# A change to a kernel

A Trainium2 kernel in raw Bass for eight cores. Each change is traced through the code before it is run; then its result is given, and at the end why.

## The inputs

From the reference program:

~~~python
kernel_name = 'mk_sandwich_d1_jaxref_r8_7ac624'
~~~

The reference program's inputs, by name, type and shape, before any split over the cores:

~~~text
L0_attn_hidden_states: float32 [4, 256, 512]
L0_attn_Wq: float32 [4096, 512]
L0_attn_Wk_down: float32 [256, 512]
L0_attn_Wv_down: float32 [256, 512]
L0_attn_Wk_up: float32 [1024, 256]
L0_attn_Wv_up: float32 [1024, 256]
L0_attn_Wo: float32 [512, 4096]
L0_ffn_gate_w: float32 [16, 512]
L0_ffn_w_gate_up: float32 [16, 256, 512]
L0_ffn_w_down: float32 [16, 512, 128]
L0_ffn_shared_w_gate_up: float32 [1024, 512]
L0_ffn_shared_w_down: float32 [512, 512]
~~~

## The kernel

This version passes the check below. Parts that the changes do not touch are left out, as marked.

~~~python
from contextlib import ExitStack
import concourse.bass as bass
from concourse import mybir
ALU = mybir.AluOpType
ACT = mybir.ActivationFunctionType
AX_X = mybir.AxisListType.X
F32 = mybir.dt.float32
F32R = mybir.dt.float32r
P = 128
EPS = 1e-5
MASKED = -1e30
N_CORES = 8
B, S, HID = 4, 256, 512
OWN, BLOCK = 128, 64
CH = HID // P
NG, HPG, D = 8, 4, 128
LAT = 64
UPC = 2
KT = S // P
EARLY, LATE = slice(0, P), slice(P, P + S)
NE, INTER, SHARED = 16, 128, 512
N_SHARED_PAIRS = SHARED // INTER // 2
PAIRS = N_SHARED_PAIRS + NE // 2
QUARTER = 512
RAW_SLOTS, CUT_SLOTS = 6, 5
PROJECTED = [((), ())] * 2 + [((i,), (i,)) for i in range(NG - 4)] + [((NG - 4,), (NG - 4, NG - 3)), ((NG - 2,), (NG - 2,))]
def weight_stream():
    stream = [("q", 0), ("lat", 0), ("q", 1), ("k", 0), ("v", 0)]
    for i in range(NG):
        stream += [("o", j) for j in PROJECTED[i][0] + PROJECTED[i][1]]
        if i + 2 < NG:
            stream.append(("q", i + 2))
    stream += [("o", NG - 1), ("gu", 0)]
    for u in range(PAIRS):
        if u + 1 < PAIRS:
            stream.append(("gu", u + 1))
        if u >= 1:
            stream.append(("dn", u - 1))
    stream.append(("dn", PAIRS - 1))
    return list(dict.fromkeys(stream))
STREAM = weight_stream()
AT = {what: c for c, what in enumerate(STREAM)}
def quarters(c):
    return 2 if STREAM[c][0] == "dn" else 4
def pool_cuts(c, q):
    what, i = STREAM[c]
    if what == "dn":
        return q == 1 and i % 2 == 0
    return q == 3 or (what == "o" and q == 2) or (what in "kv" and q == 1)
PIECES = [(c, q) for c in range(len(STREAM)) for q in range(quarters(c))]
POOL_PIECES = [x for x in PIECES if pool_cuts(*x)]
MAIN_PIECES = [x for x in PIECES if not pool_cuts(*x)]
POOL_AT = {x: n for n, x in enumerate(POOL_PIECES)}
MAIN_AT = {x: n for n, x in enumerate(MAIN_PIECES)}
def main_pieces_to(what):
    return sum(c <= AT[what] for c, _ in MAIN_PIECES)
TO_CUT = [("q", i + 3) for i in range(NG - 3)] + [("o", NG - 3), ("o", NG - 1), ("gu", 0)]
FFN_TO_CUT = [("dn", u) for u in range(PAIRS - 2)] + [("dn", PAIRS - 1)] * 2
WARM_START, WARM_MIDDLE = 9, 21
def build_program(nc, x, mask_in, w_q, w_lat, w_k, w_v, w_o, w_gate, w_gu, w_dn, out):
    dram = {"q": w_q, "o": w_o, "gu": w_gu, "dn": w_dn, "lat": w_lat, "k": w_k, "v": w_v}
    with ExitStack() as top:
        def sem(name):
            return top.enter_context(nc.semaphore(name))
        stages = []
        def allocators(stack):
            stages.append(stack)
            def tensor(name, shape, dt=F32):
                return stack.enter_context(nc.sbuf_tensor(name, shape, dt))
            return tensor, lambda name, shape: (tensor(f"{name}_hi", shape, F32R), tensor(f"{name}_lo", shape, F32R))
        def free():
            stages.pop().close()
        def fp(t):
            return t.bitcast(F32)
        psS = top.enter_context(nc.psum_tensor("psS", [P, 2, 512], F32))
        psT = top.enter_context(nc.psum_tensor("psT", [P, 2, 512], F32))
        psO = top.enter_context(nc.psum_tensor("psO", [P, 512], F32))
        psQ = top.enter_context(nc.psum_tensor("psQ", [P, 512], F32))
        psX = top.enter_context(nc.psum_tensor("psX", [P, 512], F32))
        psW = top.enter_context(nc.psum_tensor("psW", [P, 512], F32))
# ... lines 81 to 84 left out
        bank_gu = [psS[:, 0, :], psS[:, 1, :]]
        bank_hid = [psT[:, 0, 0:2 * OWN], psT[:, 1, 0:2 * OWN]]
        bank_y = psO[:]
        bank_x1 = [psX[:, 0:2 * P], psQ[:, 0:2 * P]]
        bank_logits = psW[:, 0:NE]
        sb, cut_pair = allocators(top)
        raw = [sb(f"raw{i}", [P, 4 * QUARTER]) for i in range(RAW_SLOTS)]
        cut_hi, cut_lo = zip(*[cut_pair(f"cut{i}", [P, 4 * QUARTER]) for i in range(CUT_SLOTS)])
        ident = sb("ident", [P, P])
        zero = sb("zero", [P, 1])
        neg_half = sb("neg_half", [P, 1])
        waiter = sb("waiter", [P, 2])
        mask = sb("mask", [P, P + S])
        x_own, xn_own = sb("x_own", [P, HID]), sb("xn_own", [P, HID])
        xT_hi, xT_lo = cut_pair("xT", [P, CH, S])
        bn = sb("bn", [P, 5, 6])
        mean_var = sb("mean_var", [P, 5, 2])
        veps = sb("veps", [P, 5])
        rstd = sb("rstd", [P, 5])
# ... lines 104 to 115 left out
        sb, cut_pair = allocators(ExitStack())
        lat_hi, lat_lo = zip(*[cut_pair(f"lat{part}", [P, UPC, S]) for part in ("K", "V")])
        x_other, xn_other = sb("x_other", [P, HID]), sb("xn_other", [P, HID])
        lat = sb("lat", [P, 2 * UPC, S])
        free()
        sb, cut_pair = allocators(ExitStack())
# ... lines 122 to 129 left out
        sb, cut_pair = allocators(ExitStack())
        x1 = sb("x1", [P, HID])
        x1T = sb("x1T", [P, CH, OWN])
        y_mid = sb("y_mid", [P, HID])
        silu = sb("silu", [P, 2, 2 * INTER])
        hid = sb("hid", [P, 2, 2 * INTER])
        hid_hi, hid_lo = cut_pair("hid", [P, 2, 2 * OWN])
        free()
        x_in, xn = (x_own, x_other), (xn_own, xn_other)
        x_landed = [sem(f"x_landed{i}") for i in range(2)]
        mask_landed = sem("mask_landed")
        gate_landed = sem("gate_landed")
        first_landed = [[sem(f"first_landed{c}_{q}") for q in range(4)] for c in range(2)]
        raw_landed = [sem(f"raw_landed{i}") for i in range(RAW_SLOTS)]
        out_stored = sem("out_stored")
        const_step, consts_ready = sem("const_step"), sem("consts_ready")
        hi_done, main_cut = sem("hi_done"), sem("main_cut")
        pool_hi_done, pool_cut = sem("pool_hi_done"), sem("pool_cut")
        stat_step, veps_done, rstd_done = sem("stat_step"), sem("veps_done"), sem("rstd_done")
        normed = sem("normed")
        turn_mm, xT_hi_done, xT_lo_done = sem("turn_mm"), sem("xT_hi_done"), sem("xT_lo_done")
        lat_mm, lat_even_done, lat_odd_done = sem("lat_mm"), sem("lat_even_done"), sem("lat_odd_done")
        lat_hi_done, lat_lo_done = sem("lat_hi_done"), sem("lat_lo_done")
        k_mm, k_hi_done, k_lo_done = sem("k_mm"), sem("k_hi_done"), sem("k_lo_done")
        v_mm, v_hi_done, v_lo_done = sem("v_mm"), sem("v_hi_done"), sem("v_lo_done")
        q_mm, q_sb_done, qT_mm = sem("q_mm"), sem("q_sb_done"), sem("qT_mm")
        q_hi_done, q_lo_done = sem("q_hi_done"), sem("q_lo_done")
        score_mm, score_max, nmax_done = sem("score_mm"), sem("score_max"), sem("nmax_done")
        exp_done, rinv_done, prob_done = sem("exp_done"), sem("rinv_done"), sem("prob_done")
        pT_mm, pT_hi_done, pT_lo_done = sem("pT_mm"), sem("pT_hi_done"), sem("pT_lo_done")
        o_mm, o_hi_done, o_lo_done = sem("o_mm"), sem("o_hi_done"), sem("o_lo_done")
        w_mm = sem("w_mm")
        x1_added, x1_shifted = sem("x1_added"), sem("x1_shifted")
        x1T_done, router_mm, router_exp, router_step = sem("x1T_done"), sem("router_mm"), sem("router_exp"), sem("router_step")
        gu_mm, silu_done, hid_done = sem("gu_mm"), sem("silu_done"), sem("hid_done")
        hT_mm, hid_hi_done, hid_lo_done = sem("hT_mm"), sem("hid_hi_done"), sem("hid_lo_done")
        d_mm = sem("d_mm")
        y_centred, y_added = sem("y_centred"), sem("y_added")
        def landed(c, q):
            if c < len(first_landed):
                return first_landed[c][q], 16
            slot = c % RAW_SLOTS
            return raw_landed[slot], 16 * (c // RAW_SLOTS + (slot >= len(first_landed)))
        def used_up(c):
            what, i = STREAM[c]
            return {"q": (q_mm, i + 1), "lat": (lat_mm, 4), "k": (k_mm, NG), "v": (v_mm, 4), "o": (w_mm, i + 1),
                    "gu": (gu_mm, i + 1), "dn": (d_mm, i + 1)}[what]
        def is_cut(c, q):
            return (pool_cut, POOL_AT[c, q] + 1) if pool_cuts(c, q) else (main_cut, MAIN_AT[c, q] + 1)
        def piece(slots, ring, c, q):
            return slots[c % ring][:, q * QUARTER:(q + 1) * QUARTER]
        def lat_view(bank, e):
            return bank[LAT * e:LAT * e + LAT, 0:S].rearrange("p (t c r) -> p r c t", c=4, r=2)
        X0, X1, A, R, Y = range(5)
        STAT_STEPS = 2
        block = top.enter_context(nc.Block())
        @block.sync
        def _(sp):
            def chunk(c):
                before = c - RAW_SLOTS
                if before >= 0:
                    sp.wait_ge(main_cut, sum(k <= before for k, _ in MAIN_PIECES))
                    sp.wait_ge(pool_cut, sum(k <= before for k, _ in POOL_PIECES))
                what, i = STREAM[c]
                cols = quarters(c) * QUARTER
                slot = c % RAW_SLOTS
                sp.dma_start(raw[slot][:, 0:cols], dram[what][i]).then_inc(raw_landed[slot], 16)
            sp.dma_start(x_in[0][:], x[0:P]).then_inc(x_landed[0], 16)
            for c in range(len(first_landed)):
                for q in range(4):
                    at = slice(q * QUARTER, (q + 1) * QUARTER)
                    sp.dma_start(raw[c][:, at], dram[STREAM[c][0]][0][:, at]).then_inc(first_landed[c][q], 16)
                    if c == 0 and q == 0:
                        sp.dma_start(x_in[1][:], x[P:2 * P]).then_inc(x_landed[1], 16)
            for c in range(len(first_landed), len(STREAM)):
                chunk(c)
                if c == AT["v", 0]:
                    sp.dma_start(mask[:], mask_in).then_inc(mask_landed, 16)
                if c == RAW_SLOTS:
                    sp.dma_start(w_g[:], w_gate.rearrange("p (c e) -> p c e", c=CH)).then_inc(gate_landed, 16)
            sp.wait_ge(y_added, 1)
            sp.dma_start(out[:, 0:HID // 2], xn[0][:, 0:HID // 2]).then_inc(out_stored, 16)
            sp.wait_ge(out_stored, 32)
        @block.gpsimd
        def _(pool):
            nc.gpsimd.memset(ident[:], 0.0).then_inc(const_step, 1)
            nc.gpsimd.memset(neg_half[:], -0.5).then_inc(const_step, 1)
            nc.gpsimd.memset(zero[:], 0.0).then_inc(const_step, 1)
            pool.wait_ge(const_step, 3)
            nc.gpsimd.affine_select(out=ident[:], in_=ident[:], compare_op=ALU.not_equal, fill=1.0, base=0,
                                    pattern=[[-1, P]], channel_multiplier=1).then_inc(consts_ready, 1)
            def deviation(row):
                pool.wait_ge(veps_done, row + 1)
                nc.gpsimd.tensor_tensor(rstd[:, row:row + 1], veps[:, row:row + 1], neg_half[:],
                                        ALU.pow).then_inc(rstd_done, 1)
            def cut(n):
                c, q = POOL_PIECES[n]
                src, hi, lo = piece(raw, RAW_SLOTS, c, q), piece(cut_hi, CUT_SLOTS, c, q), piece(cut_lo, CUT_SLOTS, c, q)
                pool.wait_ge(*landed(c, q))
                if c >= CUT_SLOTS:
                    pool.wait_ge(*used_up(c - CUT_SLOTS))
                nc.gpsimd.tensor_tensor(hi, src, zero[:].to_broadcast([P, QUARTER]), ALU.add).then_inc(pool_hi_done, 1)
                pool.wait_ge(pool_hi_done, n + 1)
                nc.gpsimd.tensor_tensor(lo, src, fp(hi), ALU.subtract).then_inc(pool_cut, 1)
            deviation(X0)
            deviation(X1)
            done = 0
            for n, (c, _) in enumerate(POOL_PIECES):
                if c > AT["gu", 1] and done == 0:
                    deviation(A)
                    deviation(R)
                    done = 1
                cut(n)
            deviation(Y)
        @block.tensor
        def _(pe):
            def three(dst, hi_l, lo_l, hi_r, lo_r, start, stop):
                nc.tensor.matmul(dst, hi_l, hi_r, start=start, stop=False)
                nc.tensor.matmul(dst, hi_l, lo_r, start=False, stop=False)
                return nc.tensor.matmul(dst, lo_l, hi_r, start=False, stop=stop)
            def three_each(dst, pairs, low_ready, start, stop):
                for n, (hi_l, _, (hi_r, lo_r)) in enumerate(pairs):
                    nc.tensor.matmul(dst, hi_l, hi_r, start=start and n == 0, stop=False)
                    nc.tensor.matmul(dst, hi_l, lo_r, start=False, stop=False)
                pe.wait_ge(*low_ready)
                for n, (_, lo_l, (hi_r, _)) in enumerate(pairs):
                    mm = nc.tensor.matmul(dst, lo_l, hi_r, start=False, stop=stop and n == len(pairs) - 1)
                return mm
            def weights(c, cols):
                pe.wait_ge(*is_cut(c, cols.start // QUARTER))
                return cut_hi[c % CUT_SLOTS][:, cols], cut_lo[c % CUT_SLOTS][:, cols]
            def keep_warm(n):
                for _ in range(n):
                    nc.tensor.matmul(psX[:, 0:P], ident[:], ident[:], start=True, stop=True)
            def turn_x(t):
                for c in range(CH):
                    if t == 0 and c % 2 == 0:
                        pe.wait_ge(normed, 1 + c // 2)
                    if t == 1 and c == 0:
                        pe.wait_ge(normed, 3)
                    mm = nc.tensor.transpose(bank_x[t][:, c * P:(c + 1) * P], xn[t][:, c * P:(c + 1) * P], ident[:])
                mm.then_inc(turn_mm, 1)
            def queries(g, chs=range(CH)):
                if g:
                    pe.wait_ge(q_sb_done, g)
                if g in (2, 3):
                    pe.wait_ge(k_lo_done, 2 * g + 2)
                pe.wait_ge(xT_hi_done, 1)
                for c in chs:
                    term = (xT_hi[:, c, 0:OWN], xT_lo[:, c, 0:OWN],
                            weights(AT["q", g], slice(c * QUARTER, (c + 1) * QUARTER)))
                    mm = three_each(psQ[:], [term], (xT_lo_done, 1), c == 0, c == CH - 1)
                    if c == CH - 1:
                        mm.then_inc(q_mm, 1)
            def turn_queries(g):
                pe.wait_ge(q_sb_done, g + 1)
                if g:
                    pe.wait_ge(q_lo_done, g)
                for h in range(HPG):
                    mm = nc.tensor.transpose(psX[:, h * P:(h + 1) * P], q_sb[:, h * D:(h + 1) * D], ident[:])
                mm.then_inc(qT_mm, 1)
            def latents():
                pe.wait_ge(xT_lo_done, 2)
                for c, j in [(c, j) for js in ((0, 1), (2, 3)) for c in range(CH) for j in js]:
                    hi, lo = weights(AT["lat", 0], slice(c * QUARTER + j * P, c * QUARTER + (j + 1) * P))
                    mm = three(bank_lat[j][:, 0:S], hi, lo, xT_hi[:, c, :], xT_lo[:, c, :], c == 0, c == CH - 1)
                    if c == CH - 1:
                        mm.then_inc(lat_mm, 1)
            def keys(g, bank):
                for c in range(UPC):
                    at = c * NG * D + g * D
                    hi, lo = weights(AT["k", 0], slice(at, at + D))
                    nc.tensor.matmul(bank, hi, lat_hi[0][:, c, :], start=c == 0, stop=False)
                    nc.tensor.matmul(bank, lo, lat_hi[0][:, c, :], start=False, stop=False)
                pe.wait_ge(lat_lo_done, 1)
                for c in range(UPC):
                    at = c * NG * D + g * D
                    mm = nc.tensor.matmul(bank, weights(AT["k", 0], slice(at, at + D))[0], lat_lo[0][:, c, :],
                                          start=False, stop=c == UPC - 1)
                mm.then_inc(k_mm, 1)
            def early_keys(g):
                pe.wait_ge(lat_hi_done, 1)
                if g >= 2:
                    pe.wait_ge(k_lo_done, g - 1)
                keys(g, bank_k[g % 2][:, 0:S])
            def late_keys(g):
                pe.wait_ge(q_sb_done, g // 2)
                for j in range(2):
                    keys(g + j, psQ[:, j * S:(j + 1) * S])
            def values(n):
                t, half = n % 2, n // 2
                pe.wait_ge(lat_lo_done, 2)
                if n >= 2:
                    pe.wait_ge(v_lo_done, n)
                for c in range(UPC):
                    at = c * NG * D + half * QUARTER
                    mm = three(bank_v[n], lat_hi[1][:, c, t * P:(t + 1) * P], lat_lo[1][:, c, t * P:(t + 1) * P],
                               *weights(AT["v", 0], slice(at, at + QUARTER)), c == 0, c == UPC - 1)
                mm.then_inc(v_mm, 1)
# ... lines 329 to 344 left out
            def turn_probs(g):
                pe.wait_ge(prob_done, 4 * g + 4)
                if g:
                    pe.wait_ge(pT_lo_done, g)
                else:
                    pe.wait_ge(k_lo_done, 4)
                for pair in range(2):
                    to = pair * P
                    nc.tensor.transpose(psT[:, 0, to:to + P], probs[:, pair, 0:P], ident[:])
                    nc.tensor.transpose(psT[:, 0, 2 * P + to:3 * P + to], probs[:, pair, P:2 * P], ident[:])
                    mm = nc.tensor.transpose(psT[:, 1, to:to + P], probs[:, pair, 2 * P:3 * P], ident[:])
                mm.then_inc(pT_mm, 1)
# ... lines 357 to 371 left out
            def project(g, heads):
                pe.wait_ge(o_hi_done, g + 1)
                if g == 0:
                    pe.wait_ge(v_lo_done, 4)
                mm = three_each(psW[:], [(o_hi[g % 3][:, h, :], o_lo[g % 3][:, h, :],
                                          weights(AT["o", g], slice(h * QUARTER, (h + 1) * QUARTER))) for h in heads],
                                (o_lo_done, g + 1), g == 0 and 0 in heads, g == NG - 1 and HPG - 1 in heads)
                if HPG - 1 in heads:
                    mm.then_inc(w_mm, 1)
# ... lines 381 to 418 left out
            def turn_x1():
                for c in range(CH):
                    if c % 2 == 0:
                        pe.wait_ge(normed, 4 + c // 2)
                    mm = nc.tensor.transpose(bank_x1[c // 2][:, c % 2 * P:(c % 2 + 1) * P], xn[0][:, c * P:(c + 1) * P],
                                             ident[:])
                    if c % 2:
                        mm.then_inc(turn_mm, 1)
            def gate_up(u, chs):
                pe.wait_ge(xT_hi_done, 3 + chs[-1] // 2)
                if u >= 2:
                    pe.wait_ge(hid_done, u - 1)
                for cs in (chs,) if u == 0 else [(c,) for c in chs]:
                    terms = [(xT_hi[:, c, 0:OWN], xT_lo[:, c, 0:OWN],
                              weights(AT["gu", u], slice(c * QUARTER, (c + 1) * QUARTER))) for c in cs]
                    mm = three_each(bank_gu[u % 2], terms, (xT_lo_done, 3 + cs[-1] // 2), 0 in cs, CH - 1 in cs)
                if CH - 1 in chs:
                    mm.then_inc(gu_mm, 1)
            def logits():
                pe.wait_ge(x1T_done, 2)
                pe.wait_ge(gate_landed, 16)
                for c in range(CH):
                    mm = nc.tensor.matmul(bank_logits, x1T[:, c, :], w_g[:, c, :], start=c == 0, stop=c == CH - 1)
                mm.then_inc(router_mm, 1)
            def turn_hidden(u):
                pe.wait_ge(hid_done, u + 1)
                if u >= 2:
                    pe.wait_ge(hid_lo_done, u - 1)
                for j in range(2):
                    mm = nc.tensor.transpose(bank_hid[u % 2][:, j * OWN:(j + 1) * OWN],
                                             hid[:, u % 2, j * INTER:(j + 1) * INTER], ident[:])
                mm.then_inc(hT_mm, 1)
            def down(u):
                pe.wait_ge(hid_hi_done, u + 1)
                ats = [slice(j * OWN, (j + 1) * OWN) for j in range(2)]
                for js in ((0, 1),) if u == PAIRS - 1 else ((0,), (1,)):
                    terms = [(hid_hi[:, u % 2, ats[j]], hid_lo[:, u % 2, ats[j]],
                              weights(AT["dn", u], slice(j * QUARTER, (j + 1) * QUARTER))) for j in js]
                    mm = three_each(bank_y, terms, (hid_lo_done, u + 1), u == 0 and 0 in js, u == PAIRS - 1 and 1 in js)
                mm.then_inc(d_mm, 1)
            turn_x1()
            gate_up(0, (0, 1))
            logits()
            gate_up(0, (2, 3))
            for u in range(PAIRS):
                if u + 1 < PAIRS:
                    gate_up(u + 1, range(CH))
                turn_hidden(u)
                if u >= 1:
                    down(u - 1)
            down(PAIRS - 1)
        @block.vector
        def _(dve):
            n_cut, n_stat = [0], [0]
            def cut(n):
                for c, q in MAIN_PIECES[n_cut[0]:n_cut[0] + n]:
                    n_cut[0] += 1
                    dve.wait_ge(hi_done, n_cut[0])
                    nc.vector.tensor_tensor(piece(cut_lo, CUT_SLOTS, c, q), piece(raw, RAW_SLOTS, c, q),
                                            fp(piece(cut_hi, CUT_SLOTS, c, q)), ALU.subtract).then_inc(main_cut, 1)
            def stats(row, src):
                nc.vector.bn_stats(bn[:, row, :], src).then_inc(stat_step, 1)
                n_stat[0] += STAT_STEPS
                dve.wait_ge(stat_step, n_stat[0] - 1)
                nc.vector.bn_aggr(mean_var[:, row, :], bn[:, row, :]).then_inc(stat_step, 1)
                dve.wait_ge(stat_step, n_stat[0])
                nc.vector.tensor_scalar(veps[:, row:row + 1], mean_var[:, row, 1:2], EPS, None,
                                        ALU.add).then_inc(veps_done, 1)
            def normalise(dst, src, row, parts):
                dve.wait_ge(rstd_done, row + 1)
                for part in range(parts):
                    at = slice(part * HID // parts, (part + 1) * HID // parts)
                    nc.vector.tensor_scalar(dst[:, at], src[:, at], mean_var[:, row, 0:1], rstd[:, row:row + 1],
                                            ALU.subtract, ALU.mult).then_inc(normed, 1)
            def low(done_hi, count, dst, src, hi, done, by=1):
                dve.wait_ge(done_hi, count)
                nc.vector.tensor_tensor(dst, src, fp(hi), ALU.subtract).then_inc(done, by)
            def xT_low(t):
                at = slice(t * P, (t + 1) * P)
                low(xT_hi_done, t + 1, xT_lo[:, :, at], bank_x[t].rearrange("p (c q) -> p c q", c=CH),
                    xT_hi[:, :, at], xT_lo_done)
            def odd_latents(j):
                dve.wait_ge(lat_mm, j + 1)
                src, head = lat_view(bank_lat[j], 1), 2 * j + 1
                for r in range(2):
                    nc.vector.tensor_copy(lat[LAT * r:LAT * r + LAT, :, head * 32:head * 32 + 32],
                                          src[:, r]).then_inc(lat_odd_done, 1)
            def k_low(g):
                low(k_hi_done, g + 1, k_lo[:, g, :], bank_k[g % 2][:, 0:S], k_hi[:, g, :], k_lo_done)
            def late_k_low(g):
                at = slice(g, g + 2)
                low(k_hi_done, g + 2, k_lo[:, at, :], psQ[:].rearrange("p (g k) -> p g k", g=2), k_hi[:, at, :],
                    k_lo_done, 2)
            def v_low(n):
                at = slice(n // 2 * QUARTER, (n // 2 + 1) * QUARTER)
                low(v_hi_done, n + 1, v_lo[:, n % 2, at], bank_v[n], v_hi[:, n % 2, at], v_lo_done)
            def q_low(g):
                low(q_hi_done, g + 1, q_lo[:], psX[:].rearrange("p (h e q) -> p h e q", h=HPG, e=2)[:, :, 1, :],
                    q_hi[:], q_lo_done)
            def o_low(g):
                low(o_hi_done, g + 1, o_lo[g % 3][:].rearrange("p h (e q) -> p h e q", e=2),
                    psO[:].rearrange("p (e h q) -> p h e q", e=2, h=HPG),
                    o_hi[g % 3][:].rearrange("p h (e q) -> p h e q", e=2), o_lo_done)
            def row_max(g):
                for pair in range(2):
                    dve.wait_ge(score_mm, 2 * g + pair + 1)
                    nc.vector.memset(waiter[:, pair:pair + 1], 0.0)
                    for k, cols in enumerate((EARLY, LATE)):
                        i = 2 * pair + k
                        nc.vector.tensor_tensor_reduce(
                            out=probs[:, pair, cols], in0=psS[:, pair, cols], in1=mask[:, cols], scale=float(D) ** -0.5,
                            scalar=-3e38, op0=ALU.add, op1=ALU.max, accum_out=smax[:, i:i + 1]).then_inc(score_max, 1)
                dve.wait_ge(score_max, 4 * g + 4)
                nc.vector.tensor_scalar(nmax[:], smax[:], -1.0, None, ALU.mult).then_inc(nmax_done, 1)
            def normalise_probs(g):
                dve.wait_ge(exp_done, 4 * g + 4)
                nc.vector.reciprocal(rinv[:], rsum[:]).then_inc(rinv_done, 1)
                dve.wait_ge(rinv_done, g + 1)
                for i in range(4):
                    p = probs[:, i // 2, (EARLY, LATE)[i % 2]]
                    nc.vector.tensor_scalar(p, p, rinv[:, i:i + 1], None, ALU.mult).then_inc(prob_done, 1)
            def pT_low(g):
                low(pT_hi_done, g + 1, pT_lo[:], psT[:].rearrange("p a b -> p (a b)")[:, 0:6 * P], pT_hi[:], pT_lo_done)
            for e in range(NE):
                nc.vector.memset(rank[:, e:e + 1], float(NE - e)).then_inc(router_step, 1)
            dve.wait_ge(x_landed[0], 16)
            stats(X0, x_in[0][:])
            normalise(xn[0], x_in[0], X0, 2)
            dve.wait_ge(x_landed[1], 16)
            stats(X1, x_in[1][:])
            cut(1)
            xT_low(0)
            normalise(xn[1], x_in[1], X1, 1)
            cut(3)
            xT_low(1)
            cut(main_pieces_to(("q", 1)) - n_cut[0])
            odd_latents(0)
            odd_latents(1)
            odd_latents(2)
            odd_latents(3)
            cut(2)
            for part in range(2):
                at = slice(UPC * part, UPC * (part + 1))
                low(lat_hi_done, part + 1, lat_lo[part][:], lat[:, at, :], lat_hi[part][:], lat_lo_done)
            q_low(0)
            cut(1)
# ... lines 565 to 567 left out
            row_max(0)
            k_low(1)
            cut(2)
            normalise_probs(0)
            k_low(2)
            k_low(3)
            v_low(0)
            v_low(1)
            q_low(1)
            cut(1)
            for i in range(NG):
                todo = main_pieces_to(TO_CUT[i]) - n_cut[0]
                pT_low(i)
                if i < 2:
                    late_k_low(2 * i + 4)
                if i + 1 < NG:
                    row_max(i + 1)
                cut(min(3, todo))
                if i + 1 < NG:
                    normalise_probs(i + 1)
                o_low(i)
                if i < 2:
                    v_low(i + 2)
                cut(todo - min(3, todo))
                if i + 2 < NG:
                    q_low(i + 2)
            cut(3)
            n_router = [NE]
            def then(ins):
                n_router[0] += 1
                ins.then_inc(router_step, 1)
                dve.wait_ge(router_step, n_router[0])
            dve.wait_ge(w_mm, NG)
            stats(A, psW[:])
            cut(1)
            dve.wait_ge(rstd_done, A + 1)
            nc.vector.scalar_tensor_tensor(out=x1[:], in0=psW[:], scalar=rstd[:, A:A + 1], in1=x_in[0][:],
                                           op0=ALU.mult, op1=ALU.add).then_inc(x1_added, 1)
            dve.wait_ge(x1_added, 1)
            stats(R, x1[:])
            nc.vector.scalar_tensor_tensor(out=shift[:, 0:1], in0=mean_var[:, A, 0:1], scalar=-1.0,
                                           in1=rstd[:, A:A + 1], op0=ALU.mult, op1=ALU.mult).then_inc(x1_added, 1)
            normalise(xn[0], x1, R, 2)
            cut(1)
            for half in range(2):
                cs = slice(2 * half, 2 * half + 2)
                low(xT_hi_done, 3 + half, xT_lo[:, cs, 0:OWN],
                    bank_x1[half].rearrange("p (c q) -> p c q", c=2), xT_hi[:, cs, 0:OWN], xT_lo_done)
            dve.wait_ge(x1_added, 2)
            nc.vector.tensor_scalar(x1[:], x1[:], shift[:, 0:1], None, ALU.add).then_inc(x1_shifted, 1)
            cut(1)
            def route():
                dve.wait_ge(router_mm, 1)
                then(nc.vector.tensor_reduce(tmax[:], bank_logits, AX_X, ALU.max))
                then(nc.vector.tensor_scalar(gate_p[:], bank_logits, tmax[:], None, ALU.subtract))
                cut(1)
                dve.wait_ge(router_exp, 1)
                then(nc.vector.tensor_reduce(tsum[:], gate_p[:], AX_X, ALU.add))
                then(nc.vector.reciprocal(tinv[:], tsum[:]))
                then(nc.vector.tensor_scalar(gate_p[:], gate_p[:], tinv[:], None, ALU.mult))
            def choose(best, chosen, among):
                then(nc.vector.tensor_reduce(best[:], among[:], AX_X, ALU.max))
                then(nc.vector.scalar_tensor_tensor(out=chosen[:], in0=among[:], scalar=best[:], in1=rank[:],
                                                    op0=ALU.is_equal, op1=ALU.mult))
                then(nc.vector.tensor_reduce(low_rank[:], chosen[:], AX_X, ALU.max))
                then(nc.vector.tensor_scalar(chosen[:], rank[:], low_rank[:], None, ALU.is_equal))
            def combine():
                then(nc.vector.tensor_tensor(tsum[:], top1[:], top2[:], ALU.add))
                then(nc.vector.reciprocal(tinv[:], tsum[:]))
                then(nc.vector.tensor_tensor(first[:], first[:], second[:], ALU.add))
                then(nc.vector.scalar_tensor_tensor(out=comb[:], in0=first[:], scalar=tinv[:], in1=gate_p[:],
                                                    op0=ALU.mult, op1=ALU.mult))
            def hidden(u):
                dve.wait_ge(silu_done, u + 1)
                if u >= 2:
                    dve.wait_ge(hT_mm, u - 1)
                gate_up = bank_gu[u % 2]
                if u < N_SHARED_PAIRS:
                    nc.vector.tensor_tensor(hid[:, u % 2, :], silu[:, u % 2, :], gate_up[:, 2 * INTER:4 * INTER],
                                            ALU.mult).then_inc(hid_done, 1)
                    return
                for j in range(2):
                    e = 2 * (u - N_SHARED_PAIRS) + j
                    at = slice(j * INTER, (j + 1) * INTER)
                    last = nc.vector.scalar_tensor_tensor(
                        out=hid[:, u % 2, at], in0=silu[:, u % 2, at], scalar=comb[:, e:e + 1],
                        in1=gate_up[:, (2 + j) * INTER:(3 + j) * INTER], op0=ALU.mult, op1=ALU.mult)
                last.then_inc(hid_done, 1)
            def hidden_low(u):
                low(hid_hi_done, u + 1, hid_lo[:, u % 2, :], bank_hid[u % 2], hid_hi[:, u % 2, :], hid_lo_done)
            route()
            for u in range(PAIRS):
                todo = main_pieces_to(FFN_TO_CUT[u]) - n_cut[0]
                if u < PAIRS - 1:
                    hidden(u)
                ahead = todo if u >= PAIRS - 2 else (todo + 1) // 2
                cut(ahead)
                if u == PAIRS - 2:
                    hidden(u + 1)
                if u == 0:
                    choose(top1, first, gate_p)
                hidden_low(u)
                if u == N_SHARED_PAIRS - 1:
                    then(nc.vector.scalar_tensor_tensor(out=left[:], in0=first[:], scalar=-2.0, in1=gate_p[:],
                                                        op0=ALU.mult, op1=ALU.add))
                    choose(top2, second, left)
                    combine()
                    todo = ahead
                cut(todo - ahead)
            dve.wait_ge(d_mm, PAIRS)
            dve.wait_ge(x1_shifted, 1)
            stats(Y, bank_y)
            nc.vector.tensor_scalar(y_mid[:], bank_y, mean_var[:, Y, 0:1], None, ALU.subtract).then_inc(y_centred, 1)
            dve.wait_ge(y_centred, 1)
            dve.wait_ge(rstd_done, Y + 1)
            for half in range(2):
                at = slice(half * HID // 2, (half + 1) * HID // 2)
                nc.vector.scalar_tensor_tensor(out=xn[0][:, at], in0=y_mid[:, at], scalar=rstd[:, Y:Y + 1], in1=x1[:, at],
                                               op0=ALU.mult, op1=ALU.add).then_inc(y_added, 1)
        @block.scalar
        def _(act):
            n_cut = [0]
            def copy(dst, src):
                return nc.scalar.activation(dst, src, ACT.Copy)
            def cut(n):
                for c, q in MAIN_PIECES[n_cut[0]:n_cut[0] + n]:
                    n_cut[0] += 1
                    act.wait_ge(*landed(c, q))
                    if c >= CUT_SLOTS:
                        act.wait_ge(*used_up(c - CUT_SLOTS))
                    copy(piece(cut_hi, CUT_SLOTS, c, q), piece(raw, RAW_SLOTS, c, q)).then_inc(hi_done, 1)
            def high(mm, count, dst, src, done):
                act.wait_ge(mm, count)
                copy(dst, src).then_inc(done, 1)
            def xT_high(t):
                high(turn_mm, t + 1, xT_hi[:, :, t * P:(t + 1) * P], bank_x[t].rearrange("p (c q) -> p c q", c=CH),
                     xT_hi_done)
            def even_latents(j):
                act.wait_ge(lat_mm, j + 1)
                src, head = lat_view(bank_lat[j], 0), 2 * j
                for r in range(2):
                    copy(lat[LAT * r:LAT * r + LAT, :, head * 32:head * 32 + 32], src[:, r]).then_inc(lat_even_done, 1)
            def k_high(g):
                act.wait_ge(k_mm, g + 1)
                copy(k_first[:, g, :], bank_k[g % 2][:, 0:P])
                copy(k_hi[:, g, :], bank_k[g % 2][:, 0:S]).then_inc(k_hi_done, 1)
            def late_k_high(g):
                act.wait_ge(k_mm, g + 2)
                two = psQ[:].rearrange("p (g k) -> p g k", g=2)
                copy(k_first[:, g:g + 2, :], two[:, :, 0:P])
                copy(k_hi[:, g:g + 2, :], two).then_inc(k_hi_done, 2)
            def v_high(n):
                high(v_mm, n + 1, v_hi[:, n % 2, n // 2 * QUARTER:(n // 2 + 1) * QUARTER], bank_v[n], v_hi_done)
            def q_out(g):
                if g:
                    act.wait_ge(qT_mm, g)
                high(q_mm, g + 1, q_sb[:], psQ[:], q_sb_done)
            def q_high(g):
                act.wait_ge(qT_mm, g + 1)
                if g:
                    act.wait_ge(score_mm, 2 * g)
                turned = psX[:].rearrange("p (h e q) -> p h e q", h=HPG, e=2)
                copy(q_first[:], turned[:, :, 0, :])
                copy(q_hi[:], turned[:, :, 1, :]).then_inc(q_hi_done, 1)
            def exponentials(g):
                act.wait_ge(nmax_done, g + 1)
                for i in range(4):
                    p = probs[:, i // 2, (EARLY, LATE)[i % 2]]
                    nc.scalar.activation(p, p, ACT.Exp, bias=nmax[:, i:i + 1],
                                         accum_out=rsum[:, i:i + 1]).then_inc(exp_done, 1)
            def pT_high(g):
                high(pT_mm, g + 1, pT_hi[:], psT[:].rearrange("p a b -> p (a b)")[:, 0:6 * P], pT_hi_done)
            def o_high(g):
                if g >= 3:
                    act.wait_ge(w_mm, g - 2)
                high(o_mm, g + 1, o_hi[g % 3][:].rearrange("p h (e q) -> p h e q", e=2),
                     psO[:].rearrange("p (e h q) -> p h e q", e=2, h=HPG), o_hi_done)
            cut(2)
            xT_high(0)
            cut(2)
            xT_high(1)
            cut(main_pieces_to(("lat", 0)) - n_cut[0])
            q_out(0)
            cut(main_pieces_to(("q", 1)) - n_cut[0])
            even_latents(0)
            even_latents(1)
            cut(1)
            even_latents(2)
            even_latents(3)
            cut(1)
            act.wait_ge(lat_odd_done, 8)
            act.wait_ge(lat_even_done, 8)
            for part in range(2):
                copy(lat_hi[part][:], lat[:, UPC * part:UPC * (part + 1), :]).then_inc(lat_hi_done, 1)
            q_high(0)
            cut(1)
            k_high(0)
            cut(1)
            q_out(1)
            cut(2)
            k_high(1)
            exponentials(0)
            k_high(2)
            k_high(3)
            v_high(0)
            v_high(1)
            q_high(1)
            cut(1)
            for i in range(NG):
                todo = main_pieces_to(TO_CUT[i]) - n_cut[0]
                pT_high(i)
                if i < 2:
                    late_k_high(2 * i + 4)
                cut(min(3, todo))
                if i + 1 < NG:
                    exponentials(i + 1)
                o_high(i)
                if i + 2 < NG:
                    q_out(i + 2)
                if i < 2:
                    v_high(i + 2)
                cut(todo - min(3, todo))
                if i + 2 < NG:
                    q_high(i + 2)
            cut(4)
            def silu_gate(u):
                act.wait_ge(gu_mm, u + 1)
                if u >= 2:
                    act.wait_ge(hid_done, u - 1)
                nc.scalar.activation(silu[:, u % 2, :], bank_gu[u % 2][:, 0:2 * INTER], ACT.Silu).then_inc(silu_done, 1)
            def hidden_high(u):
                high(hT_mm, u + 1, hid_hi[:, u % 2, :], bank_hid[u % 2], hid_hi_done)
            cut(1)
            for half in range(2):
                high(turn_mm, 3 + half, xT_hi[:, 2 * half:2 * half + 2, 0:OWN],
                     bank_x1[half].rearrange("p (c q) -> p c q", c=2), xT_hi_done)
            for half in range(2):
                high(xT_lo_done, 3 + half, x1T[:, 2 * half:2 * half + 2, :],
                     bank_x1[half].rearrange("p (c q) -> p c q", c=2), x1T_done)
            cut(1)
            act.wait_ge(router_step, NE + 2)
            nc.scalar.activation(gate_p[:], gate_p[:], ACT.Exp).then_inc(router_exp, 1)
            cut(1)
            for u in range(PAIRS):
                todo = main_pieces_to(FFN_TO_CUT[u]) - n_cut[0]
                if u < PAIRS - 1:
                    silu_gate(u)
                ahead = todo if u >= PAIRS - 2 else (todo + 1) // 2
                cut(ahead)
                if u == PAIRS - 2:
                    silu_gate(u + 1)
                hidden_high(u)
                cut(todo - ahead)
            act.wait_ge(y_added, 2)
            act.dma_start(out[:, HID // 2:], xn[0][:, HID // 2:]).then_inc(out_stored, 16)
def owned_blocks(half):
    return (0, 3, 1, 2) if half == 0 else (1, 2, 0, 3)
def causal_mask(half):
    import numpy as np
    tokens = np.concatenate([np.arange(b * BLOCK, (b + 1) * BLOCK) for b in owned_blocks(half)])
    octets = tokens[::8] // 8
    key_at = (np.arange(NG)[:, None] * (S // 8) + octets[None, :]).reshape(S)
    early = np.where(key_at[None, 0:P] <= tokens[0:BLOCK, None], 0.0, MASKED)
    late = np.where(key_at[None, :] <= tokens[BLOCK:OWN, None], 0.0, MASKED)
    one = np.concatenate([early, late], axis=1)
    return np.concatenate([one, one], axis=0).astype(np.float32)
def kernel(L0_attn_hidden_states, L0_attn_Wq, L0_attn_Wk_down, L0_attn_Wv_down, L0_attn_Wk_up, L0_attn_Wv_up,
           L0_attn_Wo, L0_ffn_gate_w, L0_ffn_w_gate_up, L0_ffn_w_down, L0_ffn_shared_w_gate_up,
# ... lines 836 to 849 left out
    routed = np.asarray(L0_ffn_w_gate_up).reshape(NE, 2, INTER, HID)
    w_gu = np.concatenate([shared, routed], axis=0).reshape(PAIRS, 2, 2, INTER, CH, P)
    w_gu = w_gu.transpose(0, 5, 4, 2, 1, 3).reshape(PAIRS, P, CH * 4 * INTER)
    shared = np.asarray(L0_ffn_shared_w_down).reshape(HID, 2 * N_SHARED_PAIRS, INTER).transpose(1, 2, 0)
# ... lines 854 to 866 left out
    args = [nc.dram_tensor(n, a.shape, mybir.dt.from_np(a.dtype), kind="ExternalInput").ap()
            for n, a in cores[0].items()]
    args.append(nc.dram_tensor("out", (OWN, HID), F32, kind="ExternalOutput").ap())
# ... lines 870 to 878 left out
~~~

## The check

Each version is built for the chip and then run in the instruction-level simulator with its race detector on. The run must end, and the outputs must be finite and agree with the reference within bounds. A version can fail by a data race, a semaphore race, a deadlock, NaN or inf, wrong values, a read of memory that it has not written, or a refusal by the build. The simulator fills memory that was never written with NaN and refuses most reads of bytes that still belong to an earlier tile.

## Change 1, to the kernel above

~~~diff
--- before.py
+++ after.py
@@ -42,20 +42,15 @@
 AT = {what: c for c, what in enumerate(STREAM)}
 def quarters(c):
     return 2 if STREAM[c][0] == "dn" else 4
-def pool_cuts(c, q):
-    what, i = STREAM[c]
-    if what == "dn":
-        return q == 1 and i % 2 == 0
-    return q == 3 or (what == "o" and q == 2) or (what in "kv" and q == 1)
-PIECES = [(c, q) for c in range(len(STREAM)) for q in range(quarters(c))]
-POOL_PIECES = [x for x in PIECES if pool_cuts(*x)]
-MAIN_PIECES = [x for x in PIECES if not pool_cuts(*x)]
-POOL_AT = {x: n for n, x in enumerate(POOL_PIECES)}
-MAIN_AT = {x: n for n, x in enumerate(MAIN_PIECES)}
-def main_pieces_to(what):
-    return sum(c <= AT[what] for c, _ in MAIN_PIECES)
+BY_QUARTERS = 2
+def piece_quarters(c):
+    return 1 if c < BY_QUARTERS else 2
+PIECES = [(c, q) for c in range(len(STREAM)) for q in range(0, quarters(c), piece_quarters(c))]
+PIECE_AT = {(c, q + j): n for n, (c, q) in enumerate(PIECES) for j in range(piece_quarters(c))}
+def pieces_to(what):
+    return sum(c <= AT[what] for c, _ in PIECES)
 TO_CUT = [("q", i + 3) for i in range(NG - 3)] + [("o", NG - 3), ("o", NG - 1), ("gu", 0)]
-FFN_TO_CUT = [("dn", u) for u in range(PAIRS - 2)] + [("dn", PAIRS - 1)] * 2
+FFN_TO_CUT = [("gu", 3)] + [("dn", u) for u in range(1, PAIRS - 2)] + [("dn", PAIRS - 1)] * 2
 WARM_START, WARM_MIDDLE = 9, 21
 def build_program(nc, x, mask_in, w_q, w_lat, w_k, w_v, w_o, w_gate, w_gu, w_dn, out):
     dram = {"q": w_q, "o": w_o, "gu": w_gu, "dn": w_dn, "lat": w_lat, "k": w_k, "v": w_v}
@@ -91,7 +86,6 @@
         raw = [sb(f"raw{i}", [P, 4 * QUARTER]) for i in range(RAW_SLOTS)]
         cut_hi, cut_lo = zip(*[cut_pair(f"cut{i}", [P, 4 * QUARTER]) for i in range(CUT_SLOTS)])
         ident = sb("ident", [P, P])
-        zero = sb("zero", [P, 1])
         neg_half = sb("neg_half", [P, 1])
         waiter = sb("waiter", [P, 2])
         mask = sb("mask", [P, P + S])
@@ -139,12 +133,11 @@
         x_landed = [sem(f"x_landed{i}") for i in range(2)]
         mask_landed = sem("mask_landed")
         gate_landed = sem("gate_landed")
-        first_landed = [[sem(f"first_landed{c}_{q}") for q in range(4)] for c in range(2)]
+        first_landed = [[sem(f"first_landed{c}_{q}") for q in range(4)] for c in range(BY_QUARTERS)]
         raw_landed = [sem(f"raw_landed{i}") for i in range(RAW_SLOTS)]
         out_stored = sem("out_stored")
         const_step, consts_ready = sem("const_step"), sem("consts_ready")
-        hi_done, main_cut = sem("hi_done"), sem("main_cut")
-        pool_hi_done, pool_cut = sem("pool_hi_done"), sem("pool_cut")
+        hi_done, cut_done = sem("hi_done"), sem("cut_done")
         stat_step, veps_done, rstd_done = sem("stat_step"), sem("veps_done"), sem("rstd_done")
         normed = sem("normed")
         turn_mm, xT_hi_done, xT_lo_done = sem("turn_mm"), sem("xT_hi_done"), sem("xT_lo_done")
@@ -175,9 +168,9 @@
             return {"q": (q_mm, i + 1), "lat": (lat_mm, 4), "k": (k_mm, NG), "v": (v_mm, 4), "o": (w_mm, i + 1),
                     "gu": (gu_mm, i + 1), "dn": (d_mm, i + 1)}[what]
         def is_cut(c, q):
-            return (pool_cut, POOL_AT[c, q] + 1) if pool_cuts(c, q) else (main_cut, MAIN_AT[c, q] + 1)
+            return cut_done, PIECE_AT[c, q] + 1
         def piece(slots, ring, c, q):
-            return slots[c % ring][:, q * QUARTER:(q + 1) * QUARTER]
+            return slots[c % ring][:, q * QUARTER:(q + piece_quarters(c)) * QUARTER]
         def lat_view(bank, e):
             return bank[LAT * e:LAT * e + LAT, 0:S].rearrange("p (t c r) -> p r c t", c=4, r=2)
         X0, X1, A, R, Y = range(5)
@@ -188,8 +181,7 @@
             def chunk(c):
                 before = c - RAW_SLOTS
                 if before >= 0:
-                    sp.wait_ge(main_cut, sum(k <= before for k, _ in MAIN_PIECES))
-                    sp.wait_ge(pool_cut, sum(k <= before for k, _ in POOL_PIECES))
+                    sp.wait_ge(cut_done, sum(k <= before for k, _ in PIECES))
                 what, i = STREAM[c]
                 cols = quarters(c) * QUARTER
                 slot = c % RAW_SLOTS
@@ -214,33 +206,15 @@
         def _(pool):
             nc.gpsimd.memset(ident[:], 0.0).then_inc(const_step, 1)
             nc.gpsimd.memset(neg_half[:], -0.5).then_inc(const_step, 1)
-            nc.gpsimd.memset(zero[:], 0.0).then_inc(const_step, 1)
-            pool.wait_ge(const_step, 3)
+            pool.wait_ge(const_step, 2)
             nc.gpsimd.affine_select(out=ident[:], in_=ident[:], compare_op=ALU.not_equal, fill=1.0, base=0,
                                     pattern=[[-1, P]], channel_multiplier=1).then_inc(consts_ready, 1)
             def deviation(row):
                 pool.wait_ge(veps_done, row + 1)
                 nc.gpsimd.tensor_tensor(rstd[:, row:row + 1], veps[:, row:row + 1], neg_half[:],
                                         ALU.pow).then_inc(rstd_done, 1)
-            def cut(n):
-                c, q = POOL_PIECES[n]
-                src, hi, lo = piece(raw, RAW_SLOTS, c, q), piece(cut_hi, CUT_SLOTS, c, q), piece(cut_lo, CUT_SLOTS, c, q)
-                pool.wait_ge(*landed(c, q))
-                if c >= CUT_SLOTS:
-                    pool.wait_ge(*used_up(c - CUT_SLOTS))
-                nc.gpsimd.tensor_tensor(hi, src, zero[:].to_broadcast([P, QUARTER]), ALU.add).then_inc(pool_hi_done, 1)
-                pool.wait_ge(pool_hi_done, n + 1)
-                nc.gpsimd.tensor_tensor(lo, src, fp(hi), ALU.subtract).then_inc(pool_cut, 1)
-            deviation(X0)
-            deviation(X1)
-            done = 0
-            for n, (c, _) in enumerate(POOL_PIECES):
-                if c > AT["gu", 1] and done == 0:
-                    deviation(A)
-                    deviation(R)
-                    done = 1
-                cut(n)
-            deviation(Y)
+            for row in (X0, X1, A, R, Y):
+                deviation(row)
         @block.tensor
         def _(pe):
             def three(dst, hi_l, lo_l, hi_r, lo_r, start, stop):
@@ -471,11 +445,11 @@
         def _(dve):
             n_cut, n_stat = [0], [0]
             def cut(n):
-                for c, q in MAIN_PIECES[n_cut[0]:n_cut[0] + n]:
+                for c, q in PIECES[n_cut[0]:n_cut[0] + n]:
                     n_cut[0] += 1
                     dve.wait_ge(hi_done, n_cut[0])
                     nc.vector.tensor_tensor(piece(cut_lo, CUT_SLOTS, c, q), piece(raw, RAW_SLOTS, c, q),
-                                            fp(piece(cut_hi, CUT_SLOTS, c, q)), ALU.subtract).then_inc(main_cut, 1)
+                                            fp(piece(cut_hi, CUT_SLOTS, c, q)), ALU.subtract).then_inc(cut_done, 1)
             def stats(row, src):
                 nc.vector.bn_stats(bn[:, row, :], src).then_inc(stat_step, 1)
                 n_stat[0] += STAT_STEPS
@@ -551,7 +525,7 @@
             normalise(xn[1], x_in[1], X1, 1)
             cut(3)
             xT_low(1)
-            cut(main_pieces_to(("q", 1)) - n_cut[0])
+            cut(pieces_to(("q", 1)) - n_cut[0])
             odd_latents(0)
             odd_latents(1)
             odd_latents(2)
@@ -574,24 +548,23 @@
             v_low(0)
             v_low(1)
             q_low(1)
-            cut(1)
             for i in range(NG):
-                todo = main_pieces_to(TO_CUT[i]) - n_cut[0]
+                todo = pieces_to(TO_CUT[i]) - n_cut[0]
                 pT_low(i)
                 if i < 2:
                     late_k_low(2 * i + 4)
                 if i + 1 < NG:
                     row_max(i + 1)
-                cut(min(3, todo))
+                cut(min(2, todo))
                 if i + 1 < NG:
                     normalise_probs(i + 1)
                 o_low(i)
                 if i < 2:
                     v_low(i + 2)
-                cut(todo - min(3, todo))
+                cut(todo - min(2, todo))
                 if i + 2 < NG:
                     q_low(i + 2)
-            cut(3)
+            cut(4)
             n_router = [NE]
             def then(ins):
                 n_router[0] += 1
@@ -615,12 +588,10 @@
                     bank_x1[half].rearrange("p (c q) -> p c q", c=2), xT_hi[:, cs, 0:OWN], xT_lo_done)
             dve.wait_ge(x1_added, 2)
             nc.vector.tensor_scalar(x1[:], x1[:], shift[:, 0:1], None, ALU.add).then_inc(x1_shifted, 1)
-            cut(1)
             def route():
                 dve.wait_ge(router_mm, 1)
                 then(nc.vector.tensor_reduce(tmax[:], bank_logits, AX_X, ALU.max))
                 then(nc.vector.tensor_scalar(gate_p[:], bank_logits, tmax[:], None, ALU.subtract))
-                cut(1)
                 dve.wait_ge(router_exp, 1)
                 then(nc.vector.tensor_reduce(tsum[:], gate_p[:], AX_X, ALU.add))
                 then(nc.vector.reciprocal(tinv[:], tsum[:]))
@@ -657,7 +628,7 @@
                 low(hid_hi_done, u + 1, hid_lo[:, u % 2, :], bank_hid[u % 2], hid_hi[:, u % 2, :], hid_lo_done)
             route()
             for u in range(PAIRS):
-                todo = main_pieces_to(FFN_TO_CUT[u]) - n_cut[0]
+                todo = pieces_to(FFN_TO_CUT[u]) - n_cut[0]
                 if u < PAIRS - 1:
                     hidden(u)
                 ahead = todo if u >= PAIRS - 2 else (todo + 1) // 2
@@ -690,7 +661,7 @@
             def copy(dst, src):
                 return nc.scalar.activation(dst, src, ACT.Copy)
             def cut(n):
-                for c, q in MAIN_PIECES[n_cut[0]:n_cut[0] + n]:
+                for c, q in PIECES[n_cut[0]:n_cut[0] + n]:
                     n_cut[0] += 1
                     act.wait_ge(*landed(c, q))
                     if c >= CUT_SLOTS:
@@ -746,9 +717,9 @@
             xT_high(0)
             cut(2)
             xT_high(1)
-            cut(main_pieces_to(("lat", 0)) - n_cut[0])
+            cut(pieces_to(("lat", 0)) - n_cut[0])
             q_out(0)
-            cut(main_pieces_to(("q", 1)) - n_cut[0])
+            cut(pieces_to(("q", 1)) - n_cut[0])
             even_latents(0)
             even_latents(1)
             cut(1)
@@ -772,13 +743,12 @@
             v_high(0)
             v_high(1)
             q_high(1)
-            cut(1)
             for i in range(NG):
-                todo = main_pieces_to(TO_CUT[i]) - n_cut[0]
+                todo = pieces_to(TO_CUT[i]) - n_cut[0]
                 pT_high(i)
                 if i < 2:
                     late_k_high(2 * i + 4)
-                cut(min(3, todo))
+                cut(min(2, todo))
                 if i + 1 < NG:
                     exponentials(i + 1)
                 o_high(i)
@@ -786,7 +756,7 @@
                     q_out(i + 2)
                 if i < 2:
                     v_high(i + 2)
-                cut(todo - min(3, todo))
+                cut(todo - min(2, todo))
                 if i + 2 < NG:
                     q_high(i + 2)
             cut(4)
@@ -797,19 +767,17 @@
                 nc.scalar.activation(silu[:, u % 2, :], bank_gu[u % 2][:, 0:2 * INTER], ACT.Silu).then_inc(silu_done, 1)
             def hidden_high(u):
                 high(hT_mm, u + 1, hid_hi[:, u % 2, :], bank_hid[u % 2], hid_hi_done)
-            cut(1)
+            cut(2)
             for half in range(2):
                 high(turn_mm, 3 + half, xT_hi[:, 2 * half:2 * half + 2, 0:OWN],
                      bank_x1[half].rearrange("p (c q) -> p c q", c=2), xT_hi_done)
             for half in range(2):
                 high(xT_lo_done, 3 + half, x1T[:, 2 * half:2 * half + 2, :],
                      bank_x1[half].rearrange("p (c q) -> p c q", c=2), x1T_done)
-            cut(1)
             act.wait_ge(router_step, NE + 2)
             nc.scalar.activation(gate_p[:], gate_p[:], ACT.Exp).then_inc(router_exp, 1)
-            cut(1)
             for u in range(PAIRS):
-                todo = main_pieces_to(FFN_TO_CUT[u]) - n_cut[0]
+                todo = pieces_to(FFN_TO_CUT[u]) - n_cut[0]
                 if u < PAIRS - 1:
                     silu_gate(u)
                 ahead = todo if u >= PAIRS - 2 else (todo + 1) // 2
~~~

### Trace

1. The diff, in order.
 - Helpers: `pool_cuts`, `POOL_PIECES`, `MAIN_PIECES` give way to one `PIECES` list, a quarter wide for c<2, else two quarters; `PIECE_AT` and `pieces_to` are new. `FFN_TO_CUT[0]` becomes `("gu", 3)`.
 - Tile `zero` goes. Semaphores `main_cut`, `pool_cut`, `pool_hi_done` become one `cut_done`.
 - `is_cut` and `piece` follow the new pieces; `chunk` waits on `cut_done` only.
 - Pool: `const_step` wait 3→2, cutting removed, five deviations in a row.
 - Vector and scalar: cut counts change (`cut(1)` removed, `min(3,…)`→`min(2,…)`, `cut(3)`→`cut(4)`, `cut(1)`→`cut(2)`).

2. Stream indices: q0 0, lat 1, q1 2, k 3, v 4, q2 5, q3 6, o0 7, q4 8, o1 9, q5 10, o2 11, q6 12, o3 13, q7 14, o4..o7 15..18, gu0 19, gu1 20, gu2 21, dn0 22, gu3 23, dn1 24, gu4 25, dn2 26, … gu9 35, dn7 36, dn8 37, dn9 38. Cumulative pieces: q0 4, lat 8, q1 10, k 12, v 14, q2 16, q3 18, o0 20, q4 22, q5 26, q6 30, q7 34, o5 38, o7 42, gu0 44, gu1 46, gu2 48, dn0 49, gu3 51, dn1 52, dn2 55, then +3 to dn7 70, dn8 71, dn9 72.

3. Do the widths and indices cover everything? `piece` for c=0 gives 512 columns per q. For q1, q is 0 or 2 and the slices are 0:1024 and 1024:2048. For dn, `range(0, 2, 2)` gives one piece, 0:1024, the whole load `cols = quarters(c) * QUARTER`. `PIECE_AT` has an entry for each quarter, so `cols.start // QUARTER` always finds a key. `landed(c, q)` for c<2 uses the per-quarter semaphores and pieces there are one quarter wide, so no piece spans two of them. Covered.

4. Do vector and scalar reach the same piece counts? Scalar prologue: 2, 4, 8, 10, 11, 12, 13, 14, 16. Vector: 1, 4, 10, 12, 13, then the hidden lines 565 to 567, then `cut(2)`. The old printed vector cuts summed to 15 against scalar's 16, so one hidden `cut(1)` fits; then 14 and 16. If it were absent, `todo` would absorb the difference. Both enter the loop from 16: totals 18, 22, 26, 30, 34, 38, 42, 44. After it vector: `cut(4)` 48, 49, 50. Scalar: 48, then `cut(2)` 50. FFN: u=0 to 51, u=1 to 52, u=2 55, …, u=7 70, u=8 72, u=9 0. At u=1 `todo = ahead` is 1 and the rest 0. All 72 are cut on both engines.

5. Can scalar's slot wait `used_up(c - CUT_SLOTS)` block in the prologue or attention loop? q2 needs `q_mm`≥1, met before `q_out(0)`'s copy. q3 needs `lat_mm`≥4, already waited on by `even_latents(3)`. i=1: o0 needs `q_mm`≥2, q4 needs `k_mm`≥8, already waited on by `late_k_high(6)`. i=2: o1 needs `v_mm`≥4, met before `v_high(3)` at i=1; q5 needs `q_mm`≥3. i=3: q6 needs `w_mm`≥1, now entirely after `o_high(3)`, later than before. i=5: o5 needs `w_mm`≥3. i=6: o7 needs `w_mm`≥4. i=7: gu0 needs `q_mm`≥8. Are weights cut early enough for the tensor engine? `TO_CUT` is unchanged and by the end of trip i covers q(i+3), while `q_out(i+2)` runs in trip i. The schedule places o0 for trip 2, and it is cut in trip 1; o4 and o5 for trip 6 are cut in trip 5. The tensor engine's exact calls sit in left-out lines; the printed bounds are not loosened.

6. K and v halves: `keys` reads `at = c*1024 + g*128`, so even g=0 needs both new halves, pieces 11 and 12. Scalar makes them around its even latents, vector subtracts both with `cut(2)` before `lat_lo`. Neither waits on a key matmul. `values(0)` needs quarters 0 and 2, pieces 13 and 14; scalar's `cut` before and after `k_high(0)` gives them. Vector stalls on piece 9 until scalar passes `q_out(0)`, which needs `q_mm` 1 and therefore only pieces 1 to 4. No cycle there.

7. The seam between attention and FFN. Scalar `cut(4)`: gu1 needs `w_mm`≥5, gu2 ≥6. `cut(2)`: dn0 ≥7, first half of gu3 ≥8. Could the last wait hold back something that `project(7)` needs? That needs `o_high(7)` and `o_low(7)`, both earlier in program order, and o7's pieces up to 42, cut in trip 6. Raw for gu3 needs pieces through c=17, 40, also trip 6. Vector's next cuts wait on hi 49 and 50, which scalar produces without waiting for x1's transpose. Then scalar's `xT_high` pair follows. This holds.

8. FFN loop. u=0: piece 51 needs `w_mm` 8 only. Tensor `gate_up(3)` at its u=2 needs 51, available. u=1: dn1 needs `gu_mm`≥1. u=2: gu4 needs `gu_mm`≥2, dn2 ≥3, with `silu_gate(2)` already waiting for 3. u=3: gu5 needs `d_mm`≥1, and `down(0)` runs at tensor's u=1, with dn0 cut at 49. In general gu(u+2) needs `d_mm`≥u-2, `down(u-3)` runs before `gate_up(u)`, and `silu_gate(u)` has waited for `gu_mm` u+1. u=7: gu9 `d_mm`≥5, satisfied. u=8: dn8 `d_mm`≥6, dn9 `gu_mm`≥9; then `silu_gate(9)` gets gu_mm 10 from tensor's u=8. No deadlock.

9. Slot races. Raw: sync waits `cut_done` through c-6; each increment is a completed vector subtract that followed scalar's hi copy through `hi_done`. Cut slots: scalar waits for the last reading matmul; the Trainium skill says matmuls complete in program order, so one increment covers earlier ones. Vector's lo write follows `hi_done`, hence that wait too. `cut_done` has one incrementing engine and its queue is strict FIFO.

10. Removed blocks. Pool's hi and lo writes go, and all their bytes are now written by scalar and vector. The waits lost are Pool's own `landed`, `used_up`, `pool_hi_done`. Two constants remain, so `const_step` 2 is the full count, and `neg_half` is read after it. `deviation(Y)` last matches `rstd_done` row+1 order. Vector's dropped `cut(1)` calls sit beside router steps that keep their own `router_step` waits, beside `x1`, which `x1_added` guards, and beside `q_low(1)`, guarded by `q_hi_done`. No printed line still reads `zero`, `main_cut` or `pool_cut`; left-out lines cannot be judged.

11. Legality: scalar copies to F32R and vector subtracts in SBUF, the same kinds of operand at 1024 columns. Both vector inputs start at partition 0. Space shrinks.

12. The riskiest new item is the first half of gu3 cut before the FFN loop, into the slot of o7. It closes on `act.wait_ge(*used_up(c - CUT_SLOTS))` with `w_mm`≥8, reachable as `o_low(7)` precedes vector's `cut(4)`. The forecast is a pass, with residual doubt in the left-out tensor lines.

Verdict before the run: it passes the check (chance of passing: 93 in 100).

### Result

The version passed the check. It also gave the right result on a Trainium2 chip.

## Why change 1 passed

A near version deadlocked:

~~~text
DeadlockException: Deadlock detected!
simulate(): machine quiescent with 18 timeline(s) still parked — deadlock:
  core 0 I-1037: parked on SemWait { wait: SyncWait { sync_type: semaphore, id: 129, ant_name: Some("xT_lo_done"), wait_mode: sem_ge_imm, wait_value: Some(3), wait_reg: None }, receive_overhead_ns: 29 }
  core 0 I-115: parked on SemWait { wait: SyncWait { sync_type: semaphore, id: 122, ant_name: Some("cut_done"), wait_mode: sem_ge_imm, wait_value: Some(51), wait_reg: None }, receive_overhead_ns: 0 }
[cut]
~~~

From that version to this one:

~~~diff
--- before.py
+++ after.py
@@ -768,5 +768,5 @@
             def hidden_high(u):
                 high(hT_mm, u + 1, hid_hi[:, u % 2, :], bank_hid[u % 2], hid_hi_done)
-            cut(1)
+            cut(2)
             for half in range(2):
                 high(turn_mm, 3 + half, xT_hi[:, 2 * half:2 * half + 2, 0:OWN],
@@ -775,8 +775,6 @@
                 high(xT_lo_done, 3 + half, x1T[:, 2 * half:2 * half + 2, :],
                      bank_x1[half].rearrange("p (c q) -> p c q", c=2), x1T_done)
-            cut(1)
             act.wait_ge(router_step, NE + 2)
             nc.scalar.activation(gate_p[:], gate_p[:], ACT.Exp).then_inc(router_exp, 1)
-            cut(1)
             for u in range(PAIRS):
                 todo = pieces_to(FFN_TO_CUT[u]) - n_cut[0]
~~~

The easiest place to break is the seam before the second pair of `xT_high`-like copies. After its attention loop the vector engine stands at 44 pieces. Its `cut(4)`, then a `cut(1)` after `stats(A, psW[:])`, then a `cut(1)` after `normalise(xn[0], x1, R, 2)` take it to 50. Only then do the `low(xT_hi_done, 3 + half, ...)` calls raise `xT_lo_done`. So scalar must have made hi pieces 49 and 50 before it waits on `xT_lo_done`. It does: `cut(4)` gives 48, and `cut(2)` gives 50, ahead of `high(xT_lo_done, 3 + half, ...)`.

The near version had `cut(1)` there, so scalar stopped at 49. Piece 50, the first half of gu3, came only after the x1T loop. I-1037 is parked on `xT_lo_done` at 3. The message does not name its engine: scalar's first x1T copy waits for that count, and so does the tensor engine's `gate_up(0, (0, 1))`. Either way the vector engine has not raised it. The vector engine is then held at `dve.wait_ge(hi_done, n_cut[0])` with 50, a wait the printed part does not show. I-115, on `cut_done` at 51, is likely sync's `chunk` for c=29, a consequence.

The rule comes from the code: each engine runs its waits in program order. Piece 50 itself waits for `w_mm` at 8, already waited on by vector before `stats(A, psW[:])`, and depends on nothing later.

The trace in hindsight. Step 7 decided it, with the counts from step 4: vector needs hi 49 and 50, "which scalar produces without waiting for x1's transpose", and scalar's copies follow. It did not spell out that the x1T copies wait on `xT_lo_done`, the edge that closes the near version's cycle. Step 4 guessed one hidden `cut(1)` in the vector prologue, and step 5 left the tensor engine's order in unprinted lines; the pass shows that those lines cause no deadlock or race here, though it does not reveal the hidden count. The passing chip run also shows a correct result there.

To carry over. When two engines split one piece stream and the counts between their other work are changed, tally both at every cross wait. The producer must have issued each piece that the consumer takes before the signal on which the producer itself then waits.
